# Row-max reduction of the first attention pass moved into the Vector loop, four tiles at a time, with a smaller partial-max buffer

A Trainium2 kernel in raw Bass, reviewed for correctness before it was run.

## The reference

~~~python
import numpy as np
import jax
import jax.numpy as jnp
def _softmax(x, axis=-1):
    return jax.nn.softmax(x, axis=axis)
def _gelu(x):
    return jax.nn.gelu(x, approximate=True)
def _silu(x):
    return jax.nn.silu(x)
def _sigmoid(x):
    return jax.nn.sigmoid(x)
def _layernorm(x, axis=-1, eps=1e-5):
    m = jnp.mean(x, axis=axis, keepdims=True)
    v = jnp.var(x, axis=axis, keepdims=True)
    return (x - m) / jnp.sqrt(v + eps)
def _scatter_add(tgt, idx, src, axis=0):
    return tgt.at[idx].add(src)
def _segment_sum(src, seg, n):
    return jax.ops.segment_sum(src, seg, n)
kernel_name = 'mk_conv_seq_d2_conv_nchw64_778ff8'
def setup_inputs(seed: int = 0):
    np.random.seed(seed)
    _w = jnp.asarray
    def _rec_inputs():
        import jax
        import jax.numpy as jnp
        _gk = jax.random.key(seed)
        x = -0.0009438 + 1 * jax.random.normal(jax.random.fold_in(_gk, 1), (2, 64, 96, 96), jnp.float32)
        return x
    x = _rec_inputs()
    def _L0_conv_setup():
        import jax, jax.numpy as jnp
        import numpy as np
        B, C, IC, H, W = (2, 64, 32, 96, 96)
        key = jax.random.key(seed)
        ks = jax.random.split(key, 8)
        s_in = 1.0 / np.sqrt(C)
        s_ic = 1.0 / np.sqrt(IC)
        return {'x': jax.random.normal(ks[0], (B, C, H, W), dtype=jnp.float32), 'Wg': jax.random.uniform(ks[1], (IC, C), jnp.float32, -s_in, s_in), 'bg': jax.random.uniform(ks[2], (IC,), jnp.float32, -s_in, s_in), 'Wt': jax.random.uniform(ks[3], (IC, C), jnp.float32, -s_in, s_in), 'bt': jax.random.uniform(ks[4], (IC,), jnp.float32, -s_in, s_in), 'Wp': jax.random.uniform(ks[5], (IC, C), jnp.float32, -s_in, s_in), 'bp': jax.random.uniform(ks[6], (IC,), jnp.float32, -s_in, s_in), 'Wo': jax.random.uniform(ks[7], (C, IC), jnp.float32, -s_ic, s_ic), 'bo': jax.random.uniform(jax.random.fold_in(key, 9), (C,), jnp.float32, -s_ic, s_ic)}
    _L0_conv_all = _L0_conv_setup()
    _L0_conv_in = {k: v for k, v in _L0_conv_all.items() if k in ('Wg', 'bg', 'Wt', 'bt', 'Wp', 'bp', 'Wo', 'bo', )}
    del _L0_conv_all
    def _L1_conv_setup():
        import jax, jax.numpy as jnp
        import numpy as np
        key = jax.random.key(seed)
        ks = jax.random.split(key, 7)
        B, C, H, W = (4, 64, 64, 64)
        C8 = C // 8
        return {'x': jax.random.normal(ks[0], (B, C, H, W), dtype=jnp.float32), 'Wq': jax.random.normal(ks[1], (C8, C), dtype=jnp.float32) * 0.05, 'bq': jax.random.normal(ks[2], (C8,), dtype=jnp.float32) * 0.05, 'Wk': jax.random.normal(ks[3], (C8, C), dtype=jnp.float32) * 0.05, 'bk': jax.random.normal(ks[4], (C8,), dtype=jnp.float32) * 0.05, 'Wv': jax.random.normal(ks[5], (C, C), dtype=jnp.float32) * 0.05, 'bv': jax.random.normal(ks[6], (C,), dtype=jnp.float32) * 0.05}
    _L1_conv_all = _L1_conv_setup()
    _L1_conv_in = {k: v for k, v in _L1_conv_all.items() if k in ('Wq', 'bq', 'Wk', 'bk', 'Wv', 'bv', )}
    del _L1_conv_all
    return {
        "x": x,
        "L0_conv_Wg": _L0_conv_in["Wg"],
        "L0_conv_bg": _L0_conv_in["bg"],
        "L0_conv_Wt": _L0_conv_in["Wt"],
        "L0_conv_bt": _L0_conv_in["bt"],
        "L0_conv_Wp": _L0_conv_in["Wp"],
        "L0_conv_bp": _L0_conv_in["bp"],
        "L0_conv_Wo": _L0_conv_in["Wo"],
        "L0_conv_bo": _L0_conv_in["bo"],
        "L1_conv_Wq": _L1_conv_in["Wq"],
        "L1_conv_bq": _L1_conv_in["bq"],
        "L1_conv_Wk": _L1_conv_in["Wk"],
        "L1_conv_bk": _L1_conv_in["bk"],
        "L1_conv_Wv": _L1_conv_in["Wv"],
        "L1_conv_bv": _L1_conv_in["bv"],
    }
def reference(x, L0_conv_Wg, L0_conv_bg, L0_conv_Wt, L0_conv_bt, L0_conv_Wp, L0_conv_bp, L0_conv_Wo, L0_conv_bo, L1_conv_Wq, L1_conv_bq, L1_conv_Wk, L1_conv_bk, L1_conv_Wv, L1_conv_bv):
    import jax
    import jax.numpy as jnp
    def _L0_conv_ref(x, Wg, bg, Wt, bt, Wp, bp, Wo, bo):
        import jax, jax.numpy as jnp
        import numpy as np
        B, C, IC, H, W = (2, 64, 32, 96, 96)
        b, c, h, w = x.shape
        n = h * w
        xf = x.reshape(b, c, n)
        def proj(Wc, bc):
            return jnp.einsum('bcn,oc->bon', xf, Wc) + bc[None, :, None]
        g = proj(Wg, bg)
        theta = proj(Wt, bt)
        phi = proj(Wp, bp)
        scores = jnp.einsum('bcn,bcm->bnm', theta, phi)
        att = jax.nn.softmax(scores, axis=-1)
        y = jnp.einsum('bnm,bcm->bcn', att, g)
        o = jnp.einsum('bcn,oc->bon', y, Wo) + bo[None, :, None]
        return o.reshape(b, c, h, w) + x
    def _L1_conv_ref(x, Wq, bq, Wk, bk, Wv, bv):
        import jax, jax.numpy as jnp
        import numpy as np
        B, C, H, W = x.shape
        N = H * W
        xf = x.reshape(B, C, N)
        q = jnp.einsum('dc,bcn->bnd', Wq, xf) + bq
        k = jnp.einsum('dc,bcn->bdn', Wk, xf) + bk[:, None]
        v = jnp.einsum('dc,bcn->bdn', Wv, xf) + bv[:, None]
        attn = jnp.einsum('bnd,bdm->bnm', q, k)
        attn = jax.nn.softmax(attn, axis=-2)
        out = jnp.einsum('bcm,bnm->bcn', v, attn)
        return out.reshape(B, C, H, W) + x
    def _gn(v, G=32, eps=1e-5):
        B_, C_, H_, W_ = v.shape
        g = v.reshape(B_, G, C_ // G, H_, W_)
        m = jnp.mean(g, axis=(2, 3, 4), keepdims=True)
        s = jnp.var(g, axis=(2, 3, 4), keepdims=True)
        return ((g - m) / jnp.sqrt(s + eps)).reshape(v.shape)
    def _ln_c(v, eps=1e-6):
        m = jnp.mean(v, axis=1, keepdims=True)
        s = jnp.var(v, axis=1, keepdims=True)
        return (v - m) / jnp.sqrt(s + eps)
    def _ln_t(v, eps=1e-5):
        m = jnp.mean(v, axis=-1, keepdims=True)
        s = jnp.var(v, axis=-1, keepdims=True)
        return (v - m) / jnp.sqrt(s + eps)
    def _to_tokens(v):
        B_, C_, H_, W_ = v.shape
        return v.reshape(B_, C_, H_ * W_).transpose(0, 2, 1)
    def _from_tokens(t, like):
        B_, C_, H_, W_ = like.shape
        return t.transpose(0, 2, 1).reshape(B_, C_, H_, W_)
    x = _L0_conv_ref(x, L0_conv_Wg, L0_conv_bg, L0_conv_Wt, L0_conv_bt, L0_conv_Wp, L0_conv_bp, L0_conv_Wo, L0_conv_bo)
    x = _L1_conv_ref(x, L1_conv_Wq, L1_conv_bq, L1_conv_Wk, L1_conv_bk, L1_conv_Wv, L1_conv_bv)
    return x
_drawn_inputs = setup_inputs
def setup_inputs(seed=0):
    import zlib
    import numpy as np
    out = dict(_drawn_inputs(seed))
    spreads = {}
    factors = {'L0_conv_bt': 4.802, 'L0_conv_bp': 8.0, 'L1_conv_bq': 8.0, 'L1_conv_bk': 8.0}
    for name, (base, spread) in spreads.items():
        noise = np.random.default_rng([zlib.crc32(name.encode()), seed]).standard_normal(out[name].shape)
        drawn = base * np.exp(spread * noise) if base else spread * noise
        out[name] = jnp.asarray(drawn.astype(out[name].dtype))
    for name, factor in factors.items():
        out[name] = (out[name] * factor).astype(out[name].dtype)
    return out
~~~

## The kernel before

This version passed the check below.

Parts that the change does not touch are left out, as marked.

~~~python
from contextlib import ExitStack
import concourse.bass as bass
from concourse import mybir
F32 = mybir.dt.float32
F32R = mybir.dt.float32r
ALU = mybir.AluOpType
ACT = mybir.ActivationFunctionType
AX = mybir.AxisListType
BANK = 512
D = 32
P3 = 3 * D
K = 128
W_T, W_P, W_Q, W_K = 0, 2 * P3, 4 * P3, 6 * P3
W_G = 8 * P3
W_V = W_G + 2 * D
W_O = W_V + 2 * 64
W_BG = W_O + 4 * 64
W_BV = W_BG + D
W_BT = W_BV + 64
W_BP, W_BQ, W_BK, W_BO = W_BT + 1, W_BT + 2, W_BT + 3, W_BT + 4
W_COLS = W_BT + 5
def attention_kernel(nc, x, wpack, out):
    B, C, N = x.shape
    H = N // 2
    T = N // 128
    TH = T // 2
    CH = H // BANK
    assert C == 64 and H % BANK == 0 and N % 128 == 0
    PARTS = 3
    PW = H // PARTS
    AW = 384
    AU = H // (2 * AW)
    A_SLOTS = 4
    UW = 3 * BANK
    THIRDS = 3
    THW = N // THIRDS
    assert THW == 2 * UW
    QW = UW // 4
    QD = 352
    B_SLOTS = 4
    PAIRS = T // 2
    JW = 2 * BANK
    NJ = N // JW
    FILLS = CH
    STEPS = 2 * NJ
    assert STEPS == 2 * FILLS and STEPS % 3 == 0
    LAG = 3
    def chunk_of(c, f):
        return (c * CH + f) // 2, (c * CH + f) % 2
    LAST_FILL = [max(f for c in range(2) for f in range(FILLS) if chunk_of(c, f)[0] == j) for j in range(NJ)]
    BY_USE = sorted(range(NJ), key=lambda j: LAST_FILL[j])
    SHARED = BY_USE[:4]
    ORDER = [(0, j) for j in BY_USE] + [(1, j) for j in BY_USE[4:] + SHARED]
    assert all(2 * LAST_FILL[j] + 1 + LAG < STEPS - len(SHARED) for j in SHARED)
    BY_DVE = (1, 5)
    ctx = ExitStack()
    with ctx:
        def sb(name, shape, dt=F32, stack=ctx):
            return stack.enter_context(nc.sbuf_tensor(name, shape, dt))
        def sem(name):
            return ctx.enter_context(nc.semaphore(name))
        w = sb("w", [128, W_COLS])
        w_half = sb("w_half", [128, 2, P3])
        ident = sb("ident", [128, 128])
        ones = sb("ones", [128, D])
        x_sb = sb("x_sb", [128, H])
        stat = sb("stat", [128, 2, 54])
        evac = sb("evac", [128, 2, BANK])
        kslot = sb("kslot", [K, 2, 256], F32R)
        vslot = sb("vslot", [128, 2, 128])
        vw = sb("vw", [128, 4, NJ, 64])
        with ExitStack() as l0:
            th = sb("th", [K, N], F32R, l0)
            ph = sb("ph", [K, N], F32R, l0)
            gT = sb("gT", [128, T * D], F32, l0)
            phslot = sb("phslot", [K, B_SLOTS, 128], F32R, l0)
            gslot = sb("gslot", [128, B_SLOTS, D], F32, l0)
            negmax = sb("negmax", [128, T], F32, l0)
            nmh = sb("nmh", [128, T], F32R, l0)
            nml = sb("nml", [128, T], F32, l0)
            nmT = sb("nmT", [T, 2, 128], F32R, l0)
            with ExitStack() as pass_a:
                psd = sb("psd", [K, 2, H], F32R, pass_a)
                thslot = sb("thslot", [K, A_SLOTS, 128], F32R, pass_a)
                absd = sb("absd", [128, 3, 2, AW], F32, pass_a)
                part = sb("part", [128, T, AU], F32, pass_a)
            with ExitStack() as pass_b:
                p0 = sb("p0", [128, 4, UW], F32, pass_b)
                psum_p = sb("psum_p", [128, 2, 4, QD], F32, pass_b)
                z_sb = sb("z_sb", [128, 2, QW], F32, pass_b)
                yn = sb("yn", [128, 2 * THIRDS, QW], F32, pass_b)
        with ExitStack() as l1:
            qst = sb("qst", [K, N], F32R, l1)
            with ExitStack() as build:
                kst = sb("kst", [P3, N], F32R, build)
                vT = sb("vT", [128, T * 64], F32, build)
            p1 = sb("p1", [128, 4 * NJ - len(SHARED), JW], F32, l1)
        def p1_slot(parity, tile, j):
            if tile == 0:
                return parity * NJ + j
            if j in SHARED:
                return 2 * NJ + SHARED.index(j)
            return 2 * NJ + len(SHARED) + parity * (NJ - len(SHARED)) + BY_USE[len(SHARED):].index(j)
        kst_d = nc.dram_tensor("kst_d", [P3, N], F32, kind="Internal").ap()
        vT_d = nc.dram_tensor("vT_d", [128, T * 64], F32, kind="Internal").ap()
        ps = ctx.enter_context(nc.psum_tensor("ps", [128, 8, BANK], F32))
        w_in, x_in = sem("w_in"), [sem(f"x_in{k}") for k in range(PARTS)]
        waited = sem("waited")
        id_zero, const_done = sem("id_zero"), sem("const_done")
        w_half_done = sem("w_half_done")
        proj_mm, proj_hi, proj_lo = sem("proj_mm"), sem("proj_hi"), sem("proj_lo")
        th_in = [sem(f"th_in{s}") for s in range(A_SLOTS)]
        d_mm, s_mm, s_abs, s_max = sem("d_mm"), sem("s_mm"), sem("s_abs"), sem("s_max")
        nm_all, nm_step, nm_t, nm_copied, nm_in = sem("nm_all"), sem("nm_step"), sem("nm_t"), sem("nm_copied"), sem("nm_in")
        slot_in = [sem(f"slot_in{s}") for s in range(B_SLOTS)]
        st_mm, p_exp, p_summed, p_used = sem("st_mm"), sem("p_exp"), sem("p_summed"), sem("p_used")
        rest_zero, ones_set, q_zero, o_zero, y_copied, z_mm, z_copied, z_inv, y_done = sem("rest_zero"), sem("ones_set"), sem("q_zero"), sem("o_zero"), sem("y_copied"), sem("z_mm"), sem("z_copied"), sem("z_inv"), sem("y_done")
        wo_mm, x1_done = sem("wo_mm"), sem("x1_done")
        kv_out = sem("kv_out")
        k_in = [sem(f"k_in{s}") for s in range(2)]
        v_in = [sem(f"v_in{s}") for s in range(2)]
        t_mm, t_max, t_exp = sem("t_mm"), sem("t_max"), sem("t_exp")
        m_min, m_exp, m_sum, m_inv, m_fac, vw_done = sem("m_min"), sem("m_exp"), sem("m_sum"), sem("m_inv"), sem("m_fac"), sem("vw_done")
        fill_mm, fill_copied, fill_dve, fill_pool = sem("fill_mm"), sem("fill_copied"), sem("fill_dve"), sem("fill_pool")
        result_out = [sem(f"result_out{k}") for k in range(PARTS)]
        GT, VT = 6, 4
        jobs0 = ([("theta", h, c) for c in range(CH) for h in range(2)]
                 + [("sum", 0, c) for c in range(CH)] + [("diff", 0, c) for c in range(CH)]
                 + [("phi", h, c) for h in range(2) for c in range(CH)]
                 + [("g", 0, t) for t in range(0, TH, GT)])
        jobs1 = ([("k", h, c) for h in range(2) for c in range(CH)]
                 + [("v", 0, t) for t in range(0, TH, VT)]
                 + [("q", h, c) for h in range(2) for c in range(CH)])
        K_JOBS = len(jobs0) + 2 * CH
        V_JOBS = K_JOBS + TH // VT
        JOBS = len(jobs0) + len(jobs1)
        HI_JOBS = sum(n not in "gv" for n, _, _ in jobs0 + jobs1)
        HI_JOBS0 = sum(n not in "gv" for n, _, _ in jobs0)
        stacks = {
            "theta": (th, W_T, 1, W_BT), "phi": (ph, W_P, 2, W_BP),
            "q": (qst, W_Q, 1, W_BQ), "k": (kst, W_K, 2, W_BK),
        }
        def split_target(name, h, c):
            if name in ("sum", "diff"):
                return psd[0:P3, int(name == "diff"), c * BANK:(c + 1) * BANK], 2, W_BP if name == "sum" else None
            dst, _, lo, bias = stacks[name]
            return dst[0:P3, h * H + c * BANK:h * H + (c + 1) * BANK], lo, bias
        A_CREDIT = 3
        B_CREDIT = 2 * B_SLOTS
        A_UNITS, B_UNITS = T * AU, THIRDS * T * 2
        def unit(k):
            return ps[:, 3 * (k % 2):3 * (k % 2) + 3, :]
        def half_fills(s, main, tail):
            if s < LAG:
                return [(2, STEPS - LAG + s)] if tail else []
            return [(1, s - LAG)] if main else []
        FLUSH = [(2, k) for k in range(STEPS - LAG, STEPS)] + [(1, k) for k in range(STEPS)]
        ACT_FILLS = [f for f in range(FILLS) if f not in BY_DVE]
# ... lines 159 to 164 left out
        NM, SS, EE, WW, ES, MIN, SUM, INV = 0, 10, 20, 30, 40, 50, 51, 52
        def pair_steps(eng, step):
            step(0, 0, False, False)
            step(1, 1, True, False)
            with eng.Fori(0, PAIRS // 2 - 1) as i:
                for parity in range(2):
                    step(i * 2 + (2 + parity), parity, True, True)
        def apart(eng):
            eng.sem_inc(waited, 1)
        block = ctx.enter_context(nc.Block())
        @block.sync
        def _(sp):
            def copy_words(to, of):
                return sp.dma_start(to.bitcast(F32), of.bitcast(F32))
            sp.dma_start(w[:, :], wpack).then_inc(w_in, 16)
            sp.sem_inc(p_used, B_CREDIT)
            with sp.Fori(0, B) as b:
                for k in range(PARTS):
                    sp.wait_ge(result_out[k], b * 32)
                    for h in range(2):
                        sp.dma_start(x_sb[64 * h:64 * h + 64, k * PW:(k + 1) * PW],
                                     x[bass.ds(b, 1), :, h * H + k * PW:h * H + (k + 1) * PW]
                                     .rearrange("a c n -> (a c) n")).then_inc(x_in[k], 16)
                def load_theta(s, tile):
                    copy_words(thslot[0:P3, s, :], th[0:P3, bass.ds(tile * 128, 128)]).then_inc(th_in[s], 16)
                sp.wait_ge(proj_lo, b * JOBS + len(jobs0))
                for s in range(A_SLOTS):
                    load_theta(s, s)
                with sp.Fori(0, T // A_SLOTS - 1) as i:
                    for s in range(A_SLOTS):
                        sp.wait_ge(s_mm, b * A_UNITS + i * (A_SLOTS * AU) + (s + 1) * AU)
                        load_theta(s, i * A_SLOTS + (A_SLOTS + s))
                sp.wait_ge(ones_set, b + 1)
                sp.wait_ge(nm_copied, b + 1)
                for r in range(2):
                    copy_words(th[P3 + r:P3 + r + 1, :].rearrange("a (t n) -> a t n", n=128), nmT[:, r, :]).then_inc(nm_in, 16)
                with sp.Fori(0, THIRDS) as third:
                    with sp.Fori(0, T // B_SLOTS) as i:
                        for s in range(B_SLOTS):
                            sp.wait_ge(p_used, b * B_UNITS + third * (2 * T) + i * (2 * B_SLOTS) + 2 * (s + 1))
                            copy_words(phslot[:, s, :], ph[:, bass.ds(i * (B_SLOTS * 128) + s * 128, 128)])\
                                .then_inc(slot_in[s], 16)
                            sp.dma_start(gslot[:, s, :], gT[:, bass.ds(i * (B_SLOTS * D) + s * D, D)])\
                                .then_inc(slot_in[s], 16)
                sp.wait_ge(proj_lo, b * JOBS + K_JOBS)
                for s in range(2):
                    copy_words(kslot[0:P3, s, :], kst[:, s * 256:(s + 1) * 256]).then_inc(k_in[s], 16)
                sp.dma_start(kst_d, kst[:, :].bitcast(F32)).then_inc(kv_out, 16)
                sp.wait_ge(proj_lo, b * JOBS + V_JOBS)
                for s in range(2):
                    sp.dma_start(vslot[:, s, :], vT[:, s * 128:(s + 1) * 128]).then_inc(v_in[s], 16)
                sp.dma_start(vT_d, vT[:, :]).then_inc(kv_out, 16)
                sp.wait_ge(kv_out, b * 32 + 32)
                def load_kv(s, pair):
                    sp.dma_start(kslot[0:P3, s, :].bitcast(F32), kst_d[:, bass.ds(pair * 256, 256)]).then_inc(k_in[s], 16)
                    sp.dma_start(vslot[:, s, :], vT_d[:, bass.ds(pair * 128, 128)]).then_inc(v_in[s], 16)
                with sp.Fori(0, PAIRS // 2 - 1) as i:
                    for s in range(2):
                        sp.wait_ge(vw_done, b * T + i * 4 + 2 * (s + 1))
                        load_kv(s, i * 2 + (2 + s))
                for k in range(PARTS):
                    done = (k + 1) * FILLS // PARTS
                    last = (PAIRS - 1, [f for f in BY_DVE if f < done], [f for f in ACT_FILLS if f < done])
                    sp.wait_ge(fill_dve, b * (PAIRS * len(BY_DVE)) + last[0] * len(BY_DVE) + len(last[1]))
                    apart(sp)
                    sp.wait_ge(fill_pool, b * (PAIRS * len(ACT_FILLS)) + last[0] * len(ACT_FILLS) + len(last[2]))
                    for h in range(2):
                        sp.dma_start(out[bass.ds(b, 1), :, h * H + k * PW:h * H + (k + 1) * PW]
                                     .rearrange("a c n -> (a c) n"),
                                     x_sb[64 * h:64 * h + 64, k * PW:(k + 1) * PW]).then_inc(result_out[k], 16)
            for k in range(PARTS):
                sp.wait_ge(result_out[k], B * 32)
        @block.tensor
        def _(pe):
            def project(b, jobs, base):
                for k, (name, h, c) in enumerate(jobs):
                    if k >= 8:
                        pe.wait_ge(proj_lo, b * JOBS + (base + k - 7))
                    if base == 0 and k % (2 * CH // PARTS) == 0 and k < 2 * CH:
                        pe.wait_ge(x_in[k // (2 * CH // PARTS)], b * 32 + 32)
                    o = ps[:, k % 8, :]
                    if name in ("sum", "diff"):
                        mm = nc.tensor.matmul(o[0:P3, :], w_half[:, int(name == "diff"), :],
                                              x_sb[:, c * BANK:(c + 1) * BANK], start=True, stop=True)
                    elif name in stacks:
                        col = stacks[name][1]
                        mm = nc.tensor.matmul(o[0:P3, :], w[:, col + h * P3:col + (h + 1) * P3],
                                              x_sb[:, c * BANK:(c + 1) * BANK], start=True, stop=True)
                    else:
                        col, wide, tiles = (W_G, 2 * D, GT) if name == "g" else (W_V, 2 * 64, VT)
                        for t in range(tiles):
                            mm = nc.tensor.matmul(o[:, t * wide:(t + 1) * wide],
                                                  x_sb[:, (c + t) * 128:(c + t + 1) * 128],
                                                  w[:, col:col + wide], start=True, stop=True)
                    mm.then_inc(proj_mm, 1)
            pe.sem_inc(s_max, A_CREDIT)
            pe.sem_inc(s_abs, A_CREDIT)
            pe.wait_ge(w_half_done, 4)
            pe.wait_ge(const_done, 3)
            with pe.Fori(0, B) as b:
                project(b, jobs0, 0)
                pe.wait_ge(proj_lo, b * JOBS + len(jobs0))
                pe.wait_ge(rest_zero, b * 4 + 4)
                apart(pe)
                with pe.Fori(0, T // A_SLOTS) as i:
                    for s in range(A_SLOTS):
                        pe.wait_ge(th_in[s], b * (16 * T // A_SLOTS) + i * 16 + 16)
                        at = b * A_UNITS + i * (A_SLOTS * AU) + s * AU
                        def half_unit(k, u):
                            for half in range(2):
                                col = (2 * u + half) * AW
                                mm = nc.tensor.matmul(ps[:, 4 * (u % 2) + 2 * k + half, 0:AW], thslot[:, s, :],
                                                      psd[:, k, col:col + AW], start=True, stop=True)
                            mm.then_inc(d_mm if k else s_mm, 1)
                        for u in range(AU + 1):
                            if u < AU:
                                pe.wait_ge(s_abs, at + (u + A_CREDIT - 1))
                                half_unit(1, u)
                            if u >= 1:
                                pe.wait_ge(s_max, at + (u - 1 + A_CREDIT - 1))
                                half_unit(0, u - 1)
                pe.wait_ge(nm_step, b * 2 + 2)
                nc.tensor.transpose(ps[0:T, 0, 0:128], nmh[:, :].bitcast(F32), ident[:, :])
                nc.tensor.transpose(ps[0:T, 0, 128:256], nml[:, :], ident[:, :]).then_inc(nm_t, 1)
                pe.wait_ge(nm_copied, b + 1)
                pe.wait_ge(nm_in, b * 32 + 32)
                pe.wait_ge(ones_set, b + 1)
                apart(pe)
                with pe.Fori(0, THIRDS) as third:
                    def scores(i, k):
                        if k % 2 == 0:
# ... lines 296 to 298 left out
                        for c in range(3):
                            mm = nc.tensor.matmul(unit(k)[:, c, :], phslot[:, k // 2 % B_SLOTS, :],
                                                  th[:, bass.ds(third * THW + (k % 2 * UW + c * BANK), BANK)],
                                                  start=True, stop=True)
                        mm.then_inc(st_mm, 1)
                    def products(k):
                        for g in range(4):
                            nc.tensor.matmul(ps[D * g:D * g + D, 6 + k % 2, 0:QW],
                                             gslot[:, k // 2, :], p0[:, k % 4, g * QW:(g + 1) * QW],
                                             start=False, stop=False, skip_group_check=True)
                        for g in range(4):
                            mm = nc.tensor.matmul(ps[D * g:D * g + D, 6 + k % 2, QW:2 * QW - QD],
                                                  ones[:, :], p0[:, k % 4, g * QW + QD:(g + 1) * QW],
                                                  start=False, stop=False, skip_group_check=True)
                        mm.then_inc(p_used, 1)
                    def tiles(i, last):
# ... lines 315 to 321 left out
                    pe.wait_ge(o_zero, b * (THIRDS + 1) + third + 1)
                    apart(pe)
                    with pe.Fori(0, T // B_SLOTS - 1) as i:
                        tiles(i, False)
                    tiles(T // B_SLOTS - 1, True)
                    pe.wait_ge(p_summed, b * B_UNITS + third * (2 * T) + (2 * T + B_CREDIT))
                    pe.wait_ge(y_copied, b * (2 * THIRDS) + third * 2 + 2)
                    for u in range(2):
                        for g in range(4):
                            mm = nc.tensor.matmul(ps[D * g:D * g + D, 6 + u, 0:QD], ones[:, :],
                                                  psum_p[:, u, g, :], start=True, stop=True)
                    mm.then_inc(z_mm, 1)
                pe.wait_ge(z_copied, b * THIRDS + THIRDS)
                pe.wait_ge(o_zero, b * (THIRDS + 1) + THIRDS + 1)
                for k in range(H // QW):
# ... lines 337 to 340 left out
                    for h in range(2):
                        mm = nc.tensor.matmul(ps[64 * h:64 * h + 64, k % 8, 0:QW],
                                              w[:, W_O + 64 * (k % 4):W_O + 64 * (k % 4 + 1)],
                                              yn[:, THIRDS * h + k // 4, :], start=True, stop=True)
                    mm.then_inc(wo_mm, 1)
                pe.wait_ge(x1_done, b * (H // QW) + H // QW)
# ... lines 347 to 349 left out
                def half_fill(pair, parity, hf, early):
# ... lines 351 to 359 left out
                    for c in range(2):
                        j, part = chunk_of(c, f)
                        mm = nc.tensor.matmul(ps[64 * c:64 * c + 64, bank, :], vw[:, 2 * parity + tile, j, :],
                                              p1[:, p1_slot(parity, tile, j), part * BANK:(part + 1) * BANK],
                                              start=(tile == 0), stop=(tile == 1))
                    if tile == 1:
                        mm.then_inc(fill_mm, 1)
                def step(pair, parity, main, tail):
                    for s in range(STEPS):
# ... lines 369 to 373 left out
                        for c in range(2):
                            at = j * JW + c * BANK
                            mm = nc.tensor.matmul(chunk_scores(s)[:, c, :],
                                                  kslot[:, parity, tile * 128:(tile + 1) * 128],
                                                  qst[:, at:at + BANK], start=True, stop=True)
                        mm.then_inc(t_mm, 1)
                        for back, hf in half_fills(s, main, tail):
# ... lines 381 to 387 left out
        def _(act):
# ... lines 389 to 400 left out
            act.wait_ge(w_in, 16)
            with act.Fori(0, B) as b:
                project_hi(b, jobs0, 0)
                with act.Fori(0, T // 2) as i:
                    for u in range(2 * AU):
                        act.wait_ge(d_mm, b * A_UNITS + i * (2 * AU) + (u + 1))
                        act.wait_ge(s_max, b * A_UNITS + i * (2 * AU) + (u + A_CREDIT - 2))
                        at = 4 * (u % 2) + 2
                        nc.scalar.activation(absd[:, u % 3], ps[:, at:at + 2, 0:AW], ACT.Abs).then_inc(s_abs, 1)
                act.wait_ge(nm_t, b + 1)
                nc.scalar.activation(nmT[:, :, :], ps[0:T, 0, 0:256].rearrange("p (r n) -> p r n", r=2), ACT.Copy)\
                    .then_inc(nm_copied, 1)
                with act.Fori(0, THIRDS) as third:
                    with act.Fori(0, T // 2) as i:
                        for k in range(4):
                            at = b * B_UNITS + third * (2 * T) + i * 4 + k
# ... lines 417 to 422 left out
                    act.wait_ge(y_done, b * THIRDS + third)
                    nc.scalar.activation(yn[:, bass.ds(third * 2, 2), :], ps[:, 6:8, 0:QW], ACT.Copy)\
                        .then_inc(y_copied, 1)
                    nc.scalar.activation(z_sb[:, :, QD:QW], ps[:, 6:8, QW:2 * QW - QD], ACT.Copy).then_inc(y_copied, 1)
# ... lines 427 to 441 left out
                def step(pair, parity, main, tail):
                    for s in range(STEPS):
# ... lines 444 to 450 left out
                        nc.scalar.activation(p1[:, p1_slot(parity, tile, j), :],
                                             chunk_scores(s).rearrange("p a n -> p (a n)"),
                                             ACT.Exp, bias=st[:, NM + j:NM + j + 1],
                                             accum_out=st[:, SS + j:SS + j + 1]).then_inc(t_exp, 1)
                        if s % NJ == NJ - 1:
                            act.wait_ge(m_min, b * T + pair * 2 + (tile + 1))
                            nc.scalar.activation(st[:, EE:EE + NJ], st[:, NM:NM + NJ], ACT.Exp,
                                                 bias=st[:, MIN:MIN + 1], scale=-1.0).then_inc(m_exp, 1)
                        for back, hf in half_fills(s, main, tail):
                            if hf % 2 and hf // 2 in ACT_FILLS:
                                copy_fill(pair - back, (parity + back) % 2, hf // 2, back == 1 and not tail)
                pair_steps(act, step)
                for back, hf in FLUSH:
                    if hf % 2 and hf // 2 in ACT_FILLS:
                        copy_fill(PAIRS - back, (PAIRS - back) % 2, hf // 2, False)
        @block.vector
        def _(dve):
            def project_lo(b, jobs, base, hi_base):
                his = 0
                for k, (name, h, c) in enumerate(jobs):
                    if name in "gv":
                        bias, wide, dst, n = (W_BG, D, gT, GT) if name == "g" else (W_BV, 64, vT, VT)
                        dve.wait_ge(proj_mm, b * JOBS + (base + k + 1))
                        nc.vector.tensor_tensor(
                            dst[:, :].rearrange("p (h t d) -> p h t d", h=2, d=wide)[:, :, c:c + n, :],
                            ps[:, k % 8, 0:2 * n * wide].rearrange("p (t h d) -> p h t d", h=2, d=wide),
                            w[:, bias:bias + wide].unsqueeze(1).unsqueeze(1).broadcast_to((128, 2, n, wide)),
                            ALU.add).then_inc(proj_lo, 1)
                        continue
                    his += 1
                    dst, lo, bias = split_target(name, h, c)
                    r = slice(D * lo, D * lo + D)
                    dve.wait_ge(proj_hi, b * HI_JOBS + (hi_base + his))
                    if bias is None:
                        ins = nc.vector.tensor_tensor(dst[r, :], ps[r, k % 8, :], dst[r, :].bitcast(F32), ALU.subtract)
                    else:
                        ins = nc.vector.scalar_tensor_tensor(
                            out=dst[r, :], in0=ps[r, k % 8, :], scalar=w[r, bias:bias + 1],
                            in1=dst[r, :].bitcast(F32), op0=ALU.add, op1=ALU.subtract)
                    ins.then_inc(proj_lo, 1)
            dve.sem_inc(p_summed, B_CREDIT)
            dve.wait_ge(w_in, 16)
            for h in range(2):
                r = slice(64 * h, 64 * h + 64)
                wp = w[r, W_P + h * P3:W_P + (h + 1) * P3]
                for k in range(2):
                    nc.vector.tensor_scalar(w_half[r, k, :], wp, -0.5 if h and k else 0.5, None, ALU.mult)\
                        .then_inc(w_half_done, 1)
            with dve.Fori(0, B) as b:
                project_lo(b, jobs0, 0, 0)
                with dve.Fori(0, T // 2) as i:
                    for u in range(2 * AU):
                        dve.wait_ge(s_mm, b * A_UNITS + i * (2 * AU) + (u + 1))
                        dve.wait_ge(s_abs, b * A_UNITS + i * (2 * AU) + (u + 1 + A_CREDIT))
                        apart(dve)
                        at = 4 * (u % 2)
                        nc.vector.tensor_tensor_reduce(
                            out=absd[:, u % 3], in0=ps[:, at:at + 2, 0:AW], in1=absd[:, u % 3], scale=1.0,
                            scalar=-3.0e38, op0=ALU.add, op1=ALU.max,
                            accum_out=part[:, bass.ds(i * 2 + u // AU, 1), u % AU:u % AU + 1]
                            .rearrange("p t u -> p (t u)")).then_inc(s_max, 1)
                dve.wait_ge(s_max, b * A_UNITS + (A_UNITS + A_CREDIT))
                nc.vector.tensor_reduce(negmax[:, :], part[:, :, :], AX.X, ALU.max, negate=True).then_inc(nm_all, 1)
                dve.wait_ge(nm_all, b + 1)
                nc.vector.tensor_copy(nmh[:, :], negmax[:, :]).then_inc(nm_step, 1)
                dve.wait_ge(nm_step, b * 2 + 1)
                nc.vector.tensor_tensor(nml[:, :], negmax[:, :], nmh[:, :].bitcast(F32), ALU.subtract)\
                    .then_inc(nm_step, 1)
                nc.vector.memset(ps[:, 6:8, 0:2 * QW - QD], 0.0).then_inc(o_zero, 1)
                with dve.Fori(0, THIRDS) as third:
                    def sums(i, first):
                        for k in range(4):
                            dve.wait_ge(p_exp, b * B_UNITS + third * (2 * T) + i * 4 + (k + 1))
                            mine = p0[:, k, :].rearrange("p (g q) -> p g q", g=4)[:, :, 0:QD]
                            if first and k < 2:
                                if k == 0:
                                    dve.wait_ge(z_mm, b * THIRDS + third)
                                nc.vector.tensor_copy(psum_p[:, k], mine).then_inc(p_summed, 1)
                                continue
                            dve.wait_ge(p_summed, b * B_UNITS + third * (2 * T) + i * 4 + (k - 1 + B_CREDIT))
                            nc.vector.tensor_tensor(psum_p[:, k % 2], mine, psum_p[:, k % 2], ALU.add)\
                                .then_inc(p_summed, 1)
                    sums(0, True)
                    apart(dve)
                    with dve.Fori(0, T // 2 - 1) as i:
                        sums(i + 1, False)
                    dve.wait_ge(z_copied, b * THIRDS + third + 1)
                    apart(dve)
                    nc.vector.memset(ps[:, 6:8, 0:2 * QW - QD], 0.0).then_inc(o_zero, 1)
                    dve.wait_ge(y_copied, b * (2 * THIRDS) + third * 2 + 2)
                    nc.vector.reciprocal(z_sb[:, :, :], z_sb[:, :, :]).then_inc(z_inv, 1)
                    dve.wait_ge(z_inv, b * THIRDS + third + 1)
                    y = yn[:, bass.ds(third * 2, 2), :]
                    nc.vector.tensor_tensor(y, y, z_sb[:, :, :], ALU.mult).then_inc(y_done, 1)
                    apart(dve)
                for k in range(H // QW):
                    dve.wait_ge(wo_mm, b * (H // QW) + (k + 1))
                    xs = x_sb[:, k * QW:(k + 1) * QW]
                    nc.vector.scalar_tensor_tensor(out=xs, in0=ps[:, k % 8, 0:QW], scalar=w[:, W_BO:W_BO + 1],
                                                   in1=xs, op0=ALU.add, op1=ALU.add).then_inc(x1_done, 1)
                project_lo(b, jobs1, len(jobs0), HI_JOBS0)
                FIRST = BY_DVE[0]
                def add_fill(pair, parity, f, first):
                    dve.wait_ge(fill_mm, b * (PAIRS * FILLS) + pair * FILLS + (f + 1))
                    n = BY_DVE.index(f)
                    if not first:
                        dve.wait_ge(fill_dve, b * (PAIRS * len(BY_DVE)) + pair * len(BY_DVE) + n)
                    xs = x_sb[:, f * BANK:(f + 1) * BANK]
                    nc.vector.tensor_tensor(xs, ps[:, fill_bank(parity, f), :], xs, ALU.add).then_inc(fill_dve, 1)
                def factors(pair, tile, early):
                    st = stat[:, tile, :]
                    dve.wait_ge(m_exp, b * T + pair * 2 + (tile + 1))
                    nc.vector.tensor_tensor_reduce(out=st[:, ES:ES + NJ], in0=st[:, EE:EE + NJ], in1=st[:, SS:SS + NJ],
                                                   scale=1.0, scalar=0.0, op0=ALU.mult, op1=ALU.add,
                                                   accum_out=st[:, SUM:SUM + 1]).then_inc(m_sum, 1)
                    dve.wait_ge(m_sum, b * T + pair * 2 + (tile + 1))
                    nc.vector.reciprocal(st[:, INV:INV + 1], st[:, SUM:SUM + 1]).then_inc(m_inv, 1)
                    dve.wait_ge(m_inv, b * T + pair * 2 + (tile + 1))
                    if not early:
                        dve.wait_ge(vw_done, b * T + pair * 2 + (tile - 1))
                    nc.vector.tensor_scalar(st[:, WW:WW + NJ], st[:, EE:EE + NJ], st[:, INV:INV + 1], None, ALU.mult)\
                        .then_inc(m_fac, 1)
                def step(pair, parity, main, tail):
                    for s in range(STEPS):
                        tile, j = ORDER[s]
                        st = stat[:, tile, :]
                        dve.wait_ge(t_mm, b * (PAIRS * STEPS) + pair * STEPS + (s + 1))
                        nc.vector.tensor_reduce(st[:, NM + j:NM + j + 1], chunk_scores(s)
                                                .rearrange("p a n -> p (a n)"), AX.X, ALU.max, negate=True)\
                            .then_inc(t_max, 1)
                        if s % NJ == NJ - 1:
                            dve.wait_ge(t_max, b * (PAIRS * STEPS) + pair * STEPS + (s + 1))
                            nc.vector.tensor_reduce(st[:, MIN:MIN + 1], st[:, NM:NM + NJ], AX.X, ALU.min)\
                                .then_inc(m_min, 1)
                        if s == 0 and main:
# ... lines 586 to 597 left out
        def _(pool):
# ... lines 599 to 606 left out
            with pool.Fori(0, B) as b:
                for n, rest in enumerate((psd, thslot, th, ph)):
                    nc.gpsimd.memset(rest[P3:K].bitcast(F32), 0.0).then_inc(rest_zero, 1)
                pool.wait_ge(rest_zero, b * 4 + 4)
                apart(pool)
                nc.gpsimd.memset(ph[P3:P3 + 2, :].bitcast(F32), 1.0).then_inc(ones_set, 1)
                pool.wait_ge(ones_set, b + 1)
                pool.wait_ge(x1_done, b * (H // QW) + H // QW)
                apart(pool)
                nc.gpsimd.memset(qst[P3:K].bitcast(F32), 0.0).then_inc(q_zero, 1)
                pool.wait_ge(q_zero, b + 1)
                FIRST = ACT_FILLS[0]
# ... lines 619 to 648 left out
                pool.wait_ge(fill_pool, b * (PAIRS * len(ACT_FILLS)) + PAIRS * len(ACT_FILLS))
                apart(pool)
def pack_weights(Wg, bg, Wt, bt, Wp, bp, Wo, bo, Wq, bq, Wk, bk, Wv, bv):
    import numpy as np
    pack = np.zeros((128, W_COLS), np.float32)
    def stack(col, bias_col, W, b):
# ... lines 655 to 673 left out
def kernel(**inputs):
    import numpy as np
    import concourse.bacc as bacc
    from concourse.bass_utils import run_bass_kernel_spmd
    a = {k: np.asarray(v) for k, v in inputs.items()}
    B, C, HH, WWD = a["x"].shape
# ... lines 680 to 685 left out
    aps = [nc.dram_tensor(n, v.shape, mybir.dt.from_np(v.dtype), kind="ExternalInput").ap() for n, v in arrays.items()]
    out = nc.dram_tensor("out", (B, C, HH * WWD), F32, kind="ExternalOutput").ap()
# ... lines 688 to 691 left out
~~~

## The change

The first pass of the L0 attention collects six partial row maxima per query tile and folds them into `negmax`. The new version keeps partials for only four tiles in `part` and folds them at the end of each trip of an 18-trip loop, instead of holding all 72 tiles and reducing once after the loop. `accum_out` thereby gets a static address, the buffer shrinks from 1728 to 96 bytes per partition, and the long final reduction leaves the tail of the pass. A new semaphore `nm_tile` orders reuse of `part` and the final read of `negmax`; the Sync queue also gets a separator after its `kv_out` wait.

~~~diff
--- before.py
+++ after.py
@@ -82,9 +82,9 @@
             with ExitStack() as pass_a:
                 psd = sb("psd", [K, 2, H], F32R, pass_a)
                 thslot = sb("thslot", [K, A_SLOTS, 128], F32R, pass_a)
                 absd = sb("absd", [128, 3, 2, AW], F32, pass_a)
-                part = sb("part", [128, T, AU], F32, pass_a)
+                part = sb("part", [128, 4, AU], F32, pass_a)
             with ExitStack() as pass_b:
                 p0 = sb("p0", [128, 4, UW], F32, pass_b)
                 psum_p = sb("psum_p", [128, 2, 4, QD], F32, pass_b)
                 z_sb = sb("z_sb", [128, 2, QW], F32, pass_b)
@@ -110,9 +110,9 @@
         w_half_done = sem("w_half_done")
         proj_mm, proj_hi, proj_lo = sem("proj_mm"), sem("proj_hi"), sem("proj_lo")
         th_in = [sem(f"th_in{s}") for s in range(A_SLOTS)]
         d_mm, s_mm, s_abs, s_max = sem("d_mm"), sem("s_mm"), sem("s_abs"), sem("s_max")
-        nm_all, nm_step, nm_t, nm_copied, nm_in = sem("nm_all"), sem("nm_step"), sem("nm_t"), sem("nm_copied"), sem("nm_in")
+        nm_tile, nm_step, nm_t, nm_copied, nm_in = sem("nm_tile"), sem("nm_step"), sem("nm_t"), sem("nm_copied"), sem("nm_in")
         slot_in = [sem(f"slot_in{s}") for s in range(B_SLOTS)]
         st_mm, p_exp, p_summed, p_used = sem("st_mm"), sem("p_exp"), sem("p_summed"), sem("p_used")
         rest_zero, ones_set, q_zero, o_zero, y_copied, z_mm, z_copied, z_inv, y_done = sem("rest_zero"), sem("ones_set"), sem("q_zero"), sem("o_zero"), sem("y_copied"), sem("z_mm"), sem("z_copied"), sem("z_inv"), sem("y_done")
         wo_mm, x1_done = sem("wo_mm"), sem("x1_done")
@@ -214,8 +214,9 @@
                 for s in range(2):
                     sp.dma_start(vslot[:, s, :], vT[:, s * 128:(s + 1) * 128]).then_inc(v_in[s], 16)
                 sp.dma_start(vT_d, vT[:, :]).then_inc(kv_out, 16)
                 sp.wait_ge(kv_out, b * 32 + 32)
+                apart(sp)
                 def load_kv(s, pair):
                     sp.dma_start(kslot[0:P3, s, :].bitcast(F32), kst_d[:, bass.ds(pair * 256, 256)]).then_inc(k_in[s], 16)
                     sp.dma_start(vslot[:, s, :], vT_d[:, bass.ds(pair * 128, 128)]).then_inc(v_in[s], 16)
                 with sp.Fori(0, PAIRS // 2 - 1) as i:
@@ -497,22 +498,24 @@
                     nc.vector.tensor_scalar(w_half[r, k, :], wp, -0.5 if h and k else 0.5, None, ALU.mult)\
                         .then_inc(w_half_done, 1)
             with dve.Fori(0, B) as b:
                 project_lo(b, jobs0, 0, 0)
-                with dve.Fori(0, T // 2) as i:
-                    for u in range(2 * AU):
-                        dve.wait_ge(s_mm, b * A_UNITS + i * (2 * AU) + (u + 1))
-                        dve.wait_ge(s_abs, b * A_UNITS + i * (2 * AU) + (u + 1 + A_CREDIT))
+                with dve.Fori(0, T // 4) as i:
+                    for u in range(4 * AU):
+                        if u == 0:
+                            dve.wait_ge(nm_tile, b * (T // 4) + i)
+                        dve.wait_ge(s_mm, b * A_UNITS + i * (4 * AU) + (u + 1))
+                        dve.wait_ge(s_abs, b * A_UNITS + i * (4 * AU) + (u + 1 + A_CREDIT))
                         apart(dve)
                         at = 4 * (u % 2)
                         nc.vector.tensor_tensor_reduce(
                             out=absd[:, u % 3], in0=ps[:, at:at + 2, 0:AW], in1=absd[:, u % 3], scale=1.0,
                             scalar=-3.0e38, op0=ALU.add, op1=ALU.max,
-                            accum_out=part[:, bass.ds(i * 2 + u // AU, 1), u % AU:u % AU + 1]
-                            .rearrange("p t u -> p (t u)")).then_inc(s_max, 1)
-                dve.wait_ge(s_max, b * A_UNITS + (A_UNITS + A_CREDIT))
-                nc.vector.tensor_reduce(negmax[:, :], part[:, :, :], AX.X, ALU.max, negate=True).then_inc(nm_all, 1)
-                dve.wait_ge(nm_all, b + 1)
+                            accum_out=part[:, u // AU, u % AU:u % AU + 1]).then_inc(s_max, 1)
+                    dve.wait_ge(s_max, b * A_UNITS + i * (4 * AU) + (4 * AU + A_CREDIT))
+                    nc.vector.tensor_reduce(negmax[:, bass.ds(i * 4, 4)], part[:, :, :], AX.X, ALU.max, negate=True)\
+                        .then_inc(nm_tile, 1)
+                dve.wait_ge(nm_tile, b * (T // 4) + T // 4)
                 nc.vector.tensor_copy(nmh[:, :], negmax[:, :]).then_inc(nm_step, 1)
                 dve.wait_ge(nm_step, b * 2 + 1)
                 nc.vector.tensor_tensor(nml[:, :], negmax[:, :], nmh[:, :].bitcast(F32), ALU.subtract)\
                     .then_inc(nm_step, 1)
~~~

## The check

The check is the build for the chip, then a run in the instruction-level simulator with its race detector on. The run must end, and the outputs must be finite and agree with the reference within bounds. The ways it can end:

A. it passes
B. a data race: two accesses to the same memory (SBUF, PSUM or DRAM) that nothing orders, a PSUM bank conflict among them
C. a semaphore race: a wait that different increments can meet, or an increment or clear that is not ordered with a wait and can change what the wait sees
D. deadlock or hang: instructions wait on each other for ever, whether the build finds the cycle, the simulator stops, or the run times out
E. NaN or inf turns up in an output or on the way
F. wrong values: finite, but they differ from the reference by more than the check allows
G. a read of memory that was never written or still holds another tile's data, or an access out of bounds
H. the build refuses the kernel: no space, an operand or instruction that the hardware rules do not allow, or a check of the builder such as low-precision accumulation
I. the chip stops the program with an error

## The review, before the run

Constants: N=9216, T=72, H=4608, AU=6, A_UNITS=432, A_CREDIT=3, B=2.

**Reuse of `part` (highest risk).** `part` is now `[128, 4, AU]`. All 24 cells are rewritten on every trip by `accum_out=part[:, u // AU, u % AU:u % AU + 1]`. All 24 are read by one `tensor_reduce`. Both run on Vector, and the Trainium skill's VectorE page says its pipeline drain does not make a same-engine read-after-write safe, so both directions need a semaphore.
- Write to read: the wait is `b * A_UNITS + i * (4 * AU) + (4 * AU + A_CREDIT)`. After trip i, `s_max` holds 3 (PE credit) + 432b + 24(i+1), exactly the value awaited. The last partial must therefore have completed.
- Read to next write: at `u == 0` the wait is `nm_tile >= b * (T // 4) + i`. Reductions before trip i of batch b number 18b + i, again exact. At b=0, i=0 the wait is for 0 and passes; at b=1, i=0 it is for 18, already reached.
- Only u=0 carries this wait, but later units follow it in the same queue.

**`negmax`.** Trip i writes columns 4i..4i+3 through `bass.ds(i * 4, 4)`. The last trip writes 68..71, in bounds for 72. `nmh` is copied after `nm_tile >= 18b + 18`, which needs all 18 reductions. Batch 1 now writes `negmax` earlier in the pass. The `nml` read from batch 0 is long finished by then, through `nm_step`, PE's transposes and the second pass.

**Aliasing with layer 1.** `negmax` lies under `vT` and `p1`. In batch 1 its first write still follows every wait of `project_lo(b, jobs0, ...)`, which depends on PE work issued after the last fills. `gT`, also under `p1`, was already written from that point. `part` is last in `pass_a`: `psd`+`thslot`+`absd` take 48128 bytes, and `pass_b` takes 24576+11264+3072+9216 = 48128. `part` therefore sits just past `pass_b` in both versions. Shrinking it moves no other tensor, and its new range is a prefix of the old one.

**Slot phases.** ACT still loops 36 trips of 12 units; Vector now loops 18 of 24. `s_mm` and `s_abs` waits with `i * (4 * AU)` give the same global unit number as before.

**Deadlock.** The two new waits inside the loop depend only on earlier Vector instructions, plus a PE credit issued before PE's batch loop. `s_max` rises by 432 per batch as before, so PE, ACT and SP waits on this pass still balance. The reduction only delays Vector.

**Semaphore races.** Only Vector increments `nm_tile`. `s_max` keeps its two sources, and the new target needs every increment. `apart(sp)` adds one to `waited` per batch; no line shown waits on `waited`, and SP already increments it elsewhere.

**Shapes and values.** `[128,4,6]` reduced over X gives `[128,4]`, matching the output slice. Unit u of trip i belongs to tile 4i + u//6, so columns match tiles. Maximum is exact under regrouping, so `negmax` has the same values. No cell of `part` is read before it is written.

**Build.** The semaphore count is unchanged, since `nm_all` is renamed, and no shown line still uses the old name. Runtime-offset outputs on Vector already exist (`y = yn[:, bass.ds(third * 2, 2), :]` directly after a wait). Three consecutive register-valued waits before `apart` already exist on PE (`nm_copied`, `nm_in`, `ones_set`).

**Least trusted place.** The run of three waits at `u == 0`, with more register expressions in a loop body twice as long, depends on how the builder folds waits and allocates registers. The PE precedent and the short lifetimes of the values make a refusal unlikely.

Chances: A 88%, B 3%, C 2%, D 2%, E 0.5%, F 1%, G 0.5%, H 2.5%, I 0.5%.
Forecast: A

## The result

The version passed the check.

## An earlier try

An earlier version of this change failed with a data race:

~~~text
RaceCondition: Single-core race (core 0)
WRITE(part) without proper synchronization with prior op READ(part) which is DVE instruction #113, but this WRITE is only synchronized with DVE instructions through #112.
Prior Instruction I-3738 : DVE TensorReduce out=[dt.float32@negmax_set:R[DVE_tmp_3743][[72, 128], [1, 4]]] in=[dt.float32@part_set:[[24, 128], [6, 4], [1, 6]]] op=AluOpType.max axis=AxisListType.X negate=True  update:S[nm_tile]++1
Current Instruction I-3594 : DVE TENSOR_TENSOR_REDUCE_ADD_MAX out=[dt.float32@absd_set:[[2304, 128], [1, 768]], dt.float32@part_set:[[24, 128], [1, 1]]] in=[dt.float32@ps_set:[[4096, 128], [512, 2], [1, 384]], dt.float32@absd_set:[[2304, 128], [1, 768]], -300000000000000000000000000000000000000, 1] isa_opcode=174 verify=True op_name=TENSOR_TENSOR_REDUCE_ADD_MAX rd1_en=True subdim=0 shape=CustomDveShape.TTSS imm2=0.0 row=1 perf_max=0 stateful=False 
~~~

From that version to this one:

~~~diff
--- before.py
+++ after.py
@@ -495,18 +495,20 @@
                 r = slice(64 * h, 64 * h + 64)
                 wp = w[r, W_P + h * P3:W_P + (h + 1) * P3]
                 for k in range(2):
                     nc.vector.tensor_scalar(w_half[r, k, :], wp, -0.5 if h and k else 0.5, None, ALU.mult)\
                         .then_inc(w_half_done, 1)
             with dve.Fori(0, B) as b:
                 project_lo(b, jobs0, 0, 0)
                 with dve.Fori(0, T // 4) as i:
                     for u in range(4 * AU):
+                        if u == 0:
+                            dve.wait_ge(nm_tile, b * (T // 4) + i)
                         dve.wait_ge(s_mm, b * A_UNITS + i * (4 * AU) + (u + 1))
                         dve.wait_ge(s_abs, b * A_UNITS + i * (4 * AU) + (u + 1 + A_CREDIT))
                         apart(dve)
                         at = 4 * (u % 2)
                         nc.vector.tensor_tensor_reduce(
                             out=absd[:, u % 3], in0=ps[:, at:at + 2, 0:AW], in1=absd[:, u % 3], scale=1.0,
                             scalar=-3.0e38, op0=ALU.add, op1=ALU.max,
                             accum_out=part[:, u // AU, u % AU:u % AU + 1]).then_inc(s_max, 1)
                     dve.wait_ge(s_max, b * A_UNITS + i * (4 * AU) + (4 * AU + A_CREDIT))
~~~

## Which parts matter

Each of these was run through the same check:

- the change without its part at lines 501 to 504 (from `with dve.Fori(0, T // 2) as i:`) of the kernel before: was refused by the build ("IndexError: For AP AP { tensor: Py(0x7f756d911bc0), offset: Int(0), ap: BoxedI64Pairs([[72, 128], [1, 72]]), const_val: None, runtime_checks: RuntimeChecks(None), dep_tracking_offset: None }, index DynSlice(start=RuntimeValue(val=BinaryOp(left=RuntimeValue(val=RegisterHandles(handles=(RegisterHandle(name="DVE_DVE___fori_3576_i_snap_3579", engine=DVE),)), min_val=0, max_val=35, guaranteed_mod_val=0, out_of_modulus=1), right=RuntimeValue(val=4, min_val=4, max_val=4, guaranteed_mod_val=0, out_of_modulus=4), op=mult), min_val=0, max_val=140, guaranteed_mod_v")

## Why

The riskiest change is the reuse of `part`. In the version before, each of 72 × 6 cells was written once per batch and read once after the loop. Now 24 cells are written, folded and written again on each of 18 trips, all on Vector.

**Write to read.** The reduction waits for `b * A_UNITS + i * (4 * AU) + (4 * AU + A_CREDIT)`. With 432 units per batch and 24 per trip, this is 432b + 24(i+1) + 3. The 3 comes from `pe.sem_inc(s_max, A_CREDIT)`. The value awaited is exactly what `s_max` holds once the last partial of trip i has completed. Leaving out `A_CREDIT` would let the reduction start with up to two partials outstanding (not run).

**Read to next write.** The line is `dve.wait_ge(nm_tile, b * (T // 4) + i)` at `u == 0`. Before trip i of batch b there have been 18b + i reductions, so the wait needs all of them complete. The later 23 units follow in the same queue.

The earlier try decides this place. It differed only by the `if u == 0` line and this wait, and it failed with a race on `part`: the write was "only synchronized with DVE instructions through #112", while the read was #113, a `TensorReduce`. The wait on `s_max` before the reduction orders the partial writes but not the reduction itself. The `s_mm` and `s_abs` waits come from PE and ACT, and they say nothing about the reduction's read. Program order in one queue was not accepted as ordering.

The wait also has to be no larger than this. With `+ i + 1`, Vector would stand at the wait in trip i, and the reduction that supplies the missing increment comes later in Vector's own code order. That would hang (not run).

**`negmax`.** Trip i writes `negmax[:, bass.ds(i * 4, 4)]`, columns 4i to 4i+3, ending at 71 of 72. The copy to `nmh` waits for `b * (T // 4) + T // 4`, all 18 reductions of the batch. Columns match tiles because unit u of trip i belongs to tile 4i + u // 6.

**Loop length and slice belong together.** With the old lines 501 to 504 kept (the loop header, the unit loop and its two waits, so also no `nm_tile` wait at `u == 0`), the build refused the kernel with an `IndexError`: `i` reached 35, so the start `i * 4` reached 140 on an access pattern of 72 columns. The header, the trip stride `4 * AU` in the waits and the four-column slice form one unit.

**Slots and banks.** ACT still runs 36 trips of 12 units and Vector runs 18 of 24. Both 12 and 24 are multiples of 2 and of 3, so `absd[:, u % 3]` and `4 * (u % 2)` name the same slot and the same group of four banks for the same unit on both engines; ACT reads two of the four (`4 * (u % 2) + 2` on) and Vector the other two. Three tiles per trip would give 18 units, also a multiple of both; the choice of four is not forced by this.

**Not settled.** No run removes `apart(sp)` alone, so whether the check needs it is unknown. No run removes the new `s_max` wait or the final `nm_tile` wait. Any gain in speed is not shown.

## On a chip

No chip run is shown, so the pass leaves hardware timing open. The Trainium skill's VectorE page reports that the drain between Vector operations does not protect a same-engine read-after-write, which is why the `s_max` wait before the reduction and the final `nm_tile` wait must carry the order there. The `nm_tile` wait at `u == 0` guards a write after a read, a direction for which that page gives no measurement. Whether the `s_max` increment of this custom reduce operation fires only after its accumulator has landed in `part` rests on nothing shown, and the version before relied on it too.

## The review in hindsight

The forecast of A was right. The step that decided it was "Read to next write: at `u == 0` the wait is `nm_tile >= b * (T // 4) + i`", counted as 18b + i reductions before the trip. That is the line whose absence made the earlier try fail with a race on `part`, so the review put its first attention on the right buffer and closed it with the right number.

The bounds count for `negmax` (columns 68 to 71 on the last trip) also touched what a run later showed: with the old trip count the build refuses the slice.

The place named as least trusted, three waits in a row at `u == 0`, caused no refusal. One reason given for the semaphore needed care: the review cited the skill's drain rule, which is stated for read-after-write, and extended it to the write after the read. The race report confirms that the detector demands ordering in that direction too, so the extension did no harm.

## What to carry to other kernels

When a buffer that was written once becomes one that is reused on every trip, look for two waits: one from the last write to the read, and one from the read to the first write of the next trip. A wait placed before the reader orders the earlier writers but says nothing about the reader's own completion; here the check asked that the next write be ordered after the reader, although reader and next writer sit in one engine's queue. When a loop is regrouped, check the trip count, the stride in every wait and the runtime slice together, and check that the unroll length is still a multiple of every slot and bank period.
